# A change to a kernel

A Trainium2 kernel in raw Bass. Each change is traced through the code before it is run; then its result is given, and at the end why.

## The inputs

From the reference program:

~~~python
kernel_name = 'mk_seq_preln_d1_jaxref_r4_d8db09'
~~~

The reference program's inputs, by name, type and shape:

~~~text
L0_attn_x: float32 [8, 1024, 512]
L0_attn_W_to_kv: float32 [128, 512]
L0_attn_W_compress: float32 [64, 128]
L0_attn_ln_gamma: float32 [64]
L0_attn_ln_beta: float32 [64]
L0_attn_W_q_comp: float32 [64, 64]
L0_attn_W_kv_comp: float32 [128, 64]
L0_attn_W_comp2lat: float32 [128, 64]
L0_attn_W_out_res: float32 [512, 128]
L0_attn_b_out_res: float32 [512]
L0_ffn_W1: float32 [2048, 512]
L0_ffn_W2: float32 [512, 2048]
L0_ffn_W3: float32 [2048, 512]
~~~

## The kernel

This version passes the check below. Parts that the changes do not touch are left out, as marked.

~~~python
from contextlib import ExitStack
import numpy as np
import concourse.bass as bass
from concourse import mybir
F32 = mybir.dt.float32
F32R = mybir.dt.float32r
F16 = mybir.dt.float16
BF16 = mybir.dt.bfloat16
I32 = mybir.dt.int32
ALU = mybir.AluOpType
ACT = mybir.ActivationFunctionType
AX = mybir.AxisListType
NC = 16
NH = 16
EPS = 1e-5
WTK, WCT, WQ, WK, WV, WCL, WOR, GB, BIAS, NSM = 0, 512, 576, 640, 704, 832, 896, 1408, 1410, 1922
HAD, IDN, IDD, MSK, NCST = 0, 128, 256, 320, 576
class Program:
    ENG = ("tensor", "vector", "scalar", "gpsimd", "sync")
    def __init__(self, nc, ctx):
        self.nc, self.ctx = nc, ctx
        self.queue = {e: [] for e in self.ENG}
        self.sems, self.count = {}, {}
    def sem(self, name):
        if name not in self.sems:
            self.sems[name] = self.ctx.enter_context(self.nc.semaphore(name))
            self.count[name] = 0
        return self.sems[name]
    def put(self, eng, fn, waits, sem, by=1):
        self.sem(sem)
        self.count[sem] += by
        self.queue[eng].append((fn, [w for w in waits if w is not None], sem, by))
        return sem, self.count[sem]
    def play(self, eng_name, eng):
        seen = {}
        for fn, waits, sem, by in self.queue[eng_name]:
            for s, v in waits:
                if seen.get(s, 0) < v:
                    eng.wait_ge(self.sems[s], v)
                    seen[s] = v
            fn(eng).then_inc(self.sems[sem], by)
def build_kernel(nc, x, xT, w13, w2, small, cst, tab, out):
    with ExitStack() as ctx:
        P = Program(nc, ctx)
        def sb(name, shape, dt):
            return ctx.enter_context(nc.sbuf_tensor(name, shape, dt))
        WA = sb("WA", [128, NH * 2048], F16)
        W2 = sb("W2s", [128, NH, 2, 512], F16)
# ... lines 49 to 51 left out
        hd = sb("hd", [128, 512], F32)
# ... lines 53 to 55 left out
        Q = sb("Q", [128, 512], F32R)
        Kh = sb("Kh", [128, 1024], F32R)
        Kl = sb("Kl", [128, 1024], F32R)
        V = sb("V", [128, 8, 128], F16)
        xraw = sb("xraw", [128, 2, 512], F32)
        xh = sb("xh", [128, 512], F32R)
        xl = sb("xl", [128, 512], F32R)
        VT = sb("VT", [128, 512], F32R)
        xs = sb("xs", [128, 512], F32)
        xnp = sb("xnp", [128, 2, 512], F16)
        PB = sb("PB", [128, 1024], F32)
        Ph = sb("Ph", [128, 1024], F16)
        Pl = sb("Pl", [128, 1024], F16)
        PT = sb("PT", [128, 2, 1024], F16)
        oh = sb("oh", [128, 128], F32R)
        ol = sb("ol", [128, 128], F32R)
        Mh = sb("Mh", [128, 512], F32R)
        Ml = sb("Ml", [128, 512], F32R)
        bb = sb("bb", [128, 512], F32)
        Wc = sb("Wc", [128, 4, 128], F32R)
        Wph = sb("Wph", [128, 4, 128], F32R)
        Wpl = sb("Wpl", [128, 4, 128], F32R)
        cs = sb("cst_s", [128, NCST], F32)
        id16 = sb("id16", [128, 128], F16)
        raw = sb("raw", [128, 2, 1024], F32)
        nhad = sb("nhad", [128, 128], F32)
        st = sb("st", [128, 160], F32)
        sti = sb("sti", [128, 160], I32)
        afs = sb("afs", [128, 80], F32)
        pbias = sb("pbias", [128, 4], F32)
        xTc = xs
        rows = W2[:, :, :, :].rearrange("p a b c -> p (a b c)").bitcast(F32).rearrange("p (h c) -> p h c", h=8)
        wsm = xnT[1][:, :, :, :].rearrange("p a b c -> p (a b c)").bitcast(F32)
        wn = xnT[1][:, :, :, :].rearrange("p a b c -> p (a b c)")
        Fw = WA[:, :].bitcast(F32)
        F0, F1 = Fw[:, 0:8192], Fw[:, 8192:16384]
        XY = ctx.enter_context(nc.psum_tensor("XY", [128, 1024], F32))
        PG = ctx.enter_context(nc.psum_tensor("PG", [128, 512], F32))
        PU = ctx.enter_context(nc.psum_tensor("PU", [128, 512], F32))
        PD = ctx.enter_context(nc.psum_tensor("PD", [128, 4, 512], F32))
        X, Y = XY[:, 0:512], XY[:, 512:1024]
        X16, Y16 = X.bitcast(F16), Y.bitcast(F16)
        had, idn = cs[:, HAD:HAD + 128], cs[:, IDN:IDN + 128]
        idd, msk = cs[:, IDD:IDD + 64], cs[:, MSK:MSK + 256]
        gam, bet = wsm[:, GB:GB + 1], wsm[:, GB + 1:GB + 2]
        def mm(parts, waits, sem="pe"):
            def go(e):
                for o, l, r, a, z in parts:
                    last = e.matmul(o, l, r, start=a, stop=z)
                return last
            return P.put("tensor", go, waits, sem)
        def tr(parts, ident, waits, sem="pe"):
            def go(e):
                for o, i in parts:
                    last = e.transpose(o, i, ident)
                return last
            return P.put("tensor", go, waits, sem)
        def act(o, i, func, waits, sem="act", **kw):
            return P.put("scalar", lambda e: e.activation(o, i, func, **kw), waits, sem)
        def tt(o, a, b, op, waits, sem="dve", eng="vector"):
            return P.put(eng, lambda e: e.tensor_tensor(o, a, b, op), waits, sem)
        def ts(o, a, s1, s2, op0, op1, waits, sem="dve"):
            if op1 is None:
                return P.put("vector", lambda e: e.tensor_scalar(o, a, s1, None, op0), waits, sem)
            return P.put("vector", lambda e: e.tensor_scalar(o, a, s1, s2, op0, op1), waits, sem)
        def stt(o, a, s, b, op0, op1, waits, sem="dve"):
            return P.put("vector", lambda e: e.scalar_tensor_tensor(o, a, s, b, op0, op1), waits, sem)
        def red(o, i, op, waits, sem="dve", **kw):
            return P.put("vector", lambda e: e.tensor_reduce(o, i, AX.X, op, **kw), waits, sem)
        def dma(o, i, waits, sem):
            return P.put("sync", lambda e: e.dma_start(o, i), waits, sem, 16)
        def rsqrt(v, y, t, ti, waits):
            k = ts(ti, v.bitcast(I32), 1, None, ALU.logical_shift_right, None, waits)
# ... lines 129 to 131 left out
            for _ in range(3):
                if one:
                    k = ts(t, y, y, v, ALU.mult, ALU.mult, [k, kv])
                    k = ts(y, t, 1.5, y, ALU.add, ALU.mult, [k])
                else:
                    k = tt(t, y, y, ALU.mult, [k])
                    k = tt(t, t, v, ALU.mult, [k, kv])
                    k = stt(y, t, 1.5, y, ALU.add, ALU.mult, [k])
            return k
        T = {}
        T["Xfree"] = T["Yfree"] = None
        def load_x(n):
            for t in range(4):
                r = (n % 2) * 4 + t
                w = [T["store", n - 2, t]] if n >= 2 else ([T["mx", NH - 1]] if n else [])
                T["x", n, t] = dma(ring[:, r, :], x[(n * 4 + t) * 128:(n * 4 + t + 1) * 128, :], w, f"d_x{r}")
        def xsrc(n, k):
            return (sil, hd)[k - 2][:, :] if n == 0 and k >= 2 else xraw[:, k % 2, :]
        def load_xT(n, k):
            if n == 0:
                T["xT", n, k] = dma(xsrc(n, k), xT[n, :, k, :], [], f"d_xT{k}")
                return
            w = [T["xl", n, k - 2] if k >= 2 else T["xl", n - 1, k + 2 if n > 1 else k]]
            T["xT", n, k] = dma(xraw[:, k % 2, :], xT[n, :, k, :], w, f"d_xT{k % 2}")
        k_sm = dma(wsm[:, 0:NSM], small, [], "d_small")
        for q in range(4):
            load_xT(0, q)
        k_cst = dma(cs[:, :], cst, [], "d_cst")
        for q in range(4):
            T["w2", q] = dma(F1[:, q * 2048:(q + 1) * 2048], w2[:, q * 2048:(q + 1) * 2048], [], f"d_w2{q}")
            if q == 1:
                load_x(0)
                k_tab = [dma(t[:, :], tab[i], [], f"d_tab{i}") for i, t in enumerate((cosT, sinT))]
        k_i16 = act(id16[:, :], idn, ACT.Copy, [k_cst])
        k_nh = act(nhad[:, :], had, ACT.Copy, [k_cst], scale=-1.0)
        R = ring[:, 4:8, :].rearrange("p a b -> p (a b)")
        G, U = PG[:, :], PU[:, :]
        def small_c():
            m1, m2 = st[:, 0:1], st[:, 1:2]
            k1 = red(m1, wsm[:, WTK:WTK + 512], ALU.add, [k_sm])
            k2 = red(m2, wsm[:, WCT:WCT + 64], ALU.add, [k_sm])
            k1 = ts(m1, m1, 1.0 / 512, None, ALU.mult, None, [k1])
            k2 = ts(m2, m2, 1.0 / 64, None, ALU.mult, None, [k2])
            kt = ts(R[:, 0:512], wsm[:, WTK:WTK + 512], m1, None, ALU.subtract, None, [k1])
            kc = ts(R[:, 512:576], wsm[:, WCT:WCT + 64], m2, None, ALU.subtract, None, [k2])
            T["km"] = mm([(G[:, k * 64:(k + 1) * 64], R[:, k * 128:(k + 1) * 128], R[:, 512:576], True, True)
                          for k in range(4)], [kt, kc])
        def small_c2():
            km, xv = T["km"], G[:, 0:256].rearrange("p (k c) -> p k c", k=4)
            kh = act(Wc[:, :, 0:64], xv, ACT.Copy, [km])
            T["Wc"] = tt(Wc[:, :, 64:128], xv, Wc[:, :, 0:64].bitcast(F32), ALU.subtract, [kh])
        def small_p():
            wf = R[:, 576:1088].rearrange("p (i c) -> p i c", i=4)
            wg = R[:, 1088:1600].rearrange("p (i c) -> p i c", i=4)
            for i, base in ((0, WQ), (2, WK)):
                src = wsm[:, base:base + 64]
                for h in range(2):
                    ts(wf[:, i, h * 64:h * 64 + 64], src, 1.0, None, ALU.mult, None, [k_sm])
                    ts(wf[:, i + 1, h * 64:h * 64 + 32], src[:, 32:64], -1.0, None, ALU.mult, None, [k_sm])
                    k = ts(wf[:, i + 1, h * 64 + 32:h * 64 + 64], src[:, 0:32], 1.0, None, ALU.mult, None, [k_sm])
            kb = mm([(U[:, i:i + 1], wf[0:64, i, :], bet[0:64, :], True, True) for i in range(4)], [k])
            T["pbias"] = P.put("vector", lambda e: e.tensor_copy(pbias[:, :], U[:, 0:4]), [kb], "dve")
            kg = ts(wg, wf, gam, None, ALU.mult, None, [k])
            kh = act(Wph[:, :, :], wg, ACT.Copy, [kg])
            T["Wp"] = tt(Wpl[:, :, :], wg, Wph[:, :, :].bitcast(F32), ALU.subtract, [kh])
        def small_m():
            ka = tt(R[:, 0:512], wsm[:, WTK:WTK + 512], wsm[:, WOR:WOR + 512], ALU.add, [k_sm, T["km"]])
            k1 = mm([(U[0:64, :], wsm[:, WCL:WCL + 64], R[:, 0:512], True, True)], [ka, T["pbias"]])
            kt = act(R[0:64, 1088:1600], U[0:64, :], ACT.Copy, [k1, T["Wp"]])
            k2 = mm([(G, wsm[0:64, WV:WV + 128], R[0:64, 1088:1600], True, True)], [kt, T["Wc"]])
            kM = act(R[:, 0:512], G, ACT.Copy, [k2, k1])
            T["m2"] = kM, kt
        def small_m2():
            kM, kt = T["m2"]
            kb = mm([(U, bet[0:64, :].broadcast_to([64, 128]), R[0:64, 0:512], True, True)], [kM, kt])
            kg = ts(R[:, 576:1088], R[:, 0:512], gam, None, ALU.mult, None, [kM])
            kh = act(Mh[:, :], R[:, 576:1088], ACT.Copy, [kg])
            T["bb"] = tt(bb[:, :], U, wsm[:, BIAS:BIAS + 512], ALU.add, [kb])
            T["M"] = tt(Ml[:, :], R[:, 576:1088], Mh[:, :].bitcast(F32), ALU.subtract, [kh])
        def attention(n):
            c, first = n % 2, n == 0
            pos = c * 512
            def stats():
                if n:
                    load_x(n)
            def xstats(ts_):
# ... lines 218 to 222 left out
                for t in ts_:
                    r = (n % 2) * 4 + t
                    k = P.put("vector", lambda e, t=t: e.bn_aggr(st[:, 32 + 2 * t:34 + 2 * t], st[:, 8 + 6 * t:14 + 6 * t]),
                              [T["xs1", n, t]], "dve")
                T["xst", n] = k
                if n:
                    bias(ts_)
            def bias(ts_):
                for t in ts_:
                    r = (n % 2) * 4 + t
                    T["xb", n, t] = tt(ring[:, r, :], ring[:, r, :], bb[:, :], ALU.add,
                                       [T["xs1", n, t], T["bb"]], "pool", "gpsimd")
            def conv(k):
                def go():
                    w = [T["xT", n, k], T["cp", n, k - 1] if k else T.get(("cp", n - 1, 3))]
                    T["xh", n, k] = act(xh[:, :], xsrc(n, k), ACT.Copy, w)
                    T["xl", n, k] = tt(xl[:, :], xsrc(n, k), xh[:, :].bitcast(F32), ALU.subtract,
                                       [T["xh", n, k], w[1]])
                    if n and k < 2:
                        load_xT(n, k + 2)
                return go
            def cproj(k):
                def go():
                    T["cp", n, k] = mm([(X, Wc[:, k, :], xh[:, :], k == 0, False),
                                        (X, Wc[:, k, :], xl[:, :], False, k == 3)],
                                       [T["xl", n, k], T["Wc"]] + ([T.pop("Xfree")] if k == 0 else []))
                return go
            def latent():
                T["cT"] = act(xTc[:, :], X, ACT.Copy, [T["cp", n, 3], T.get("xsfree")])
                T["Xfree"] = T["cT"]
            def latent2():
                T["ct"] = mm([(Y[:, t * 64:t * 64 + 64], xTc[:, t * 128:(t + 1) * 128], idd, True, True)
                              for t in range(4)], [T["cT"], T.pop("Yfree"), k_cst])
                c0 = PB[:, 0:256]
                T["c0"] = T["Yfree"] = act(c0, Y[:, 0:256], ACT.Copy, [T["ct"], T.get("PBfree"), T.get("Ph")])
            def squares():
                c0, c1 = PB[:, 0:256], PB[:, 256:512]
                k = tt(c1, c0, c0, ALU.mult, [T["c0"], T.get("PBfree")])
                T["sq"] = red(st[:, 40:44], c1.rearrange("p (t c) -> p t c", t=4), ALU.add, [k])
            def norm1():
# ... lines 263 to 275 left out
            def vT():
                k = tr([(X16[:, t * 128:(t + 1) * 128], V[:, 4 * c + t, :]) for t in range(4)], id16[:, :],
                       [T["V", n], T.pop("Xfree"), k_i16])
                T["VT"] = act(VT[:, :], X16[:, 0:512], ACT.Copy, [k, T.get("VTfree")], scale=1.0 / 256)
                T["Xfree"] = T["VT"]
            def proj(i):
                def go():
                    T["pj", i] = mm([(X, Wph[:, i, :], VT[:, :], True, False), (X, Wpl[:, i, :], VT[:, :], False, True),
                                     (Y, Wph[:, i + 1, :], VT[:, :], True, False), (Y, Wpl[:, i + 1, :], VT[:, :], False, True)],
                                    [T["VT"], T.pop("Xfree"), T.pop("Yfree"), T["Wp"]])
                    T["VTfree"] = T["pj", i]
                    a, b = PB[:, 0:512], PB[:, 512:1024]
                    ka = stt(a, X, pbias[:, i:i + 1], cosT[:, pos:pos + 512], ALU.add, ALU.mult,
                             [T["pj", i], T["V", n], T.get("rope"), T["pbias"], k_tab[0]])
                    T["Xfree"] = ka
                    kb = stt(b, Y, pbias[:, i + 1:i + 2], sinT[:, pos:pos + 512], ALU.add, ALU.mult,
                             [T["pj", i], T.get("rope"), T.get("PBfree"), k_tab[1]])
                    T["Yfree"] = kb
                    k = tt(a, a, b, ALU.add, [ka, kb])
                    if i == 0:
                        kq = act(Q[:, :], a, ACT.Copy, [k, T.get("Qfree")])
                        T["Q"] = tt(Q[64:128, :], a[64:128, :], Q[64:128, :].bitcast(F32), ALU.subtract, [kq])
                    else:
                        kk = act(Kh[:, pos:pos + 512], a, ACT.Copy, [k, T.get("Qfree")])
                        T["K"] = tt(Kl[:, pos:pos + 512], a, Kh[:, pos:pos + 512].bitcast(F32), ALU.subtract, [kk])
                    T["rope"] = T["Q"] if i == 0 else T["K"]
                return go
            def tile(ti):
                t, ns = ti % 4, ti + 1
                W = max(256, ns * 128)
# ... lines 306 to 323 left out
                def exps():
# ... lines 325 to 331 left out
                    for a in range(0, w, 512):
                        z = min(w, a + 512)
                        T["Ph", a] = T["Ph"] = act(Ph[:, a:z], PB[:, a:z], ACT.Copy, [k, T.get("Tlast")], scale=4096.0)
                def low():
                    w = ns * 128
                    for a in range(0, w, 512):
                        z = min(w, a + 512)
                        T["Pl", a] = T["Pl"] = stt(Pl[:, a:z], PB[:, a:z], 4096.0, Ph[:, a:z], ALU.mult, ALU.subtract,
                                                   [T["Ph", a], T.get("Tlast")])
                    T["PBfree"] = T["Pl"]
                    k = ts(rinv, rsum, float(2 ** 20), None, ALU.mult, None, [T["exp", ti % 2], T.get(("x2", ti % 2))])
                    T["rinv", ti % 2] = P.put("vector", lambda e: e.reciprocal(rinv, rinv), [k], "dve")
                def trans(g):
                    s0, s1 = 4 * g, min(ns, 4 * g + 4)
                    m = s1 - s0
                    k = tr([(Y16[:, (h * m + s) * 128:(h * m + s + 1) * 128], (Ph, Pl)[h][:, (s0 + s) * 128:(s0 + s + 1) * 128])
                            for h in range(2) for s in range(m)], id16[:, :], [T["Pl", 512 * g], T.pop("Yfree")])
                    T["Tlast"] = k
                    k = act(PT[:, g, 0:2 * m * 128], Y16[:, 0:2 * m * 128], ACT.Copy, [k, T.get(("PVg", g))])
                    T["Yfree"] = T["PT", g] = k
# ... lines 352 to 377 left out
                def xtr():
                    T["XT"] = k = tr([(X16[:, (h * 4 + j) * 128:(h * 4 + j + 1) * 128], xnp[:, h, j * 128:(j + 1) * 128])
                                      for h in range(2) for j in range(4)], id16[:, :], [T["xn16"], T.pop("Xfree")])
                    k = act(xnT[n % 2][:, :, :, t * 128:(t + 1) * 128], X16.rearrange("p (h j c) -> p h j c", h=2, j=4),
                            ACT.Copy, [k, T.get(("Uend", n - 2))] + ([T["wt", NH - 1]] if n == 1 else []))
                    T["Xfree"] = T["xn", n, t] = k
# ... lines 384 to 407 left out
        def col0(t, i):
            return st[:, 64 + 4 * t + i:65 + 4 * t + i]
        def scores0(t):
            W, s = max(256, t * 128 + 128), PD[:, t, :]
            q = Q[:, t * 128:(t + 1) * 128]
            T["Qfree"] = k = mm([(s[:, 0:W], q, Kh[:, 0:W], True, False), (s[:, 0:W], q, Kl[:, 0:W], False, True)],
                                [T["Q"], T["K"]])
            d = s[:, t * 128:(t + 1) * 128]
            T["sc0", t] = tt(d, d, msk[:, 0:128], ALU.add, [k])
        def max0(t):
            k = red(col0(t, 1), PD[:, t, 0:t * 128 + 128], ALU.max, [T["sc0", t]])
            T["max0", t] = ts(col0(t, 0), col0(t, 1), -0.125, None, ALU.mult, None, [k])
        def exp0(t):
            w = t * 128 + 128
            T["exp0", t] = P.put("scalar", lambda e: e.activation(
                E0[t], PD[:, t, 0:w], ACT.Exp, bias=col0(t, 0), scale=0.125, accum_out=col0(t, 1)), [T["max0", t], T["rope"]], "act")
        def high0(t):
            T["Ph0", t] = act(H0[t], E0[t], ACT.Copy, [T["exp0", t]], scale=4096.0)
        def low0(t):
            T["Pl0", t] = T["PBfree"] = T["Pl"] = stt(L0[t], E0[t], 4096.0, H0[t], ALU.mult, ALU.subtract, [T["Ph0", t]])
            k = ts(col0(t, 2), col0(t, 1), float(2 ** 20), None, ALU.mult, None, [T["exp0", t]])
            T["rinv0", t] = P.put("vector", lambda e: e.reciprocal(col0(t, 2), col0(t, 2)), [k], "dve")
        def trans0(t):
            m, g, name = t + 1, t % 2, "XY"[t % 2] + "free"
            b = (X16, Y16)[t % 2]
            T["Tlast"] = T["tr0", t] = k = tr([(b[:, (h * m + s) * 128:(h * m + s + 1) * 128], (H0, L0)[h][t][:, s * 128:(s + 1) * 128])
                                               for h in range(2) for s in range(m)], id16[:, :], [T["Pl0", t], T.pop(name)])
            T["PT0", t] = T[name] = act(PT[:, g, 0:2 * m * 128], b[:, 0:2 * m * 128], ACT.Copy, [k, T.get(("PVg", g))])
        def pv0(t):
            m, g, b = t + 1, t % 2, PD[:, t, 0:128]
            parts = [(b, V[:, s, :], PT[:, g, (h * m + s) * 128:(h * m + s + 1) * 128], (s, h) == (0, 0), (s, h) == (m - 1, 1))
                     for s in range(m) for h in range(2)]
            T["PVg", g] = T["PVlast"] = k = mm(parts, [T["PT0", t], T["exp0", t]])
            k = P.put("vector", lambda e: e.tensor_copy(oh[:, :], b), [k, T.get("opm")], "dve")
            T["o"] = tt(ol[:, :], b, oh[:, :].bitcast(F32), ALU.subtract, [k])
        def outp0(t):
            b, xt = PD[:, t, :], ring[:, t, :]
            T["opm"] = k = mm([(b, oh[:, :], Mh[:, :], True, False), (b, oh[:, :], Ml[:, :], False, False),
                               (b, ol[:, :], Mh[:, :], False, True)], [T["o"], T["M"]])
            k = stt(xt, b, col0(t, 2), xt, ALU.mult, ALU.add, [k, T["rinv0", t], T["xb", 0, t]])
            T["x2", t % 2] = k
            T["bn0", t] = P.put("vector", lambda e: e.bn_stats(st[:, 8 + 6 * t:14 + 6 * t], xt), [k], "dve")
        def norm0():
            for t in range(4):
                k = P.put("vector", lambda e, t=t: e.bn_aggr(st[:, 32 + 2 * t:34 + 2 * t], st[:, 8 + 6 * t:14 + 6 * t]),
                          [T["bn0", t]], "dve")
            var = st[:, 32:40].rearrange("p (t c) -> p t c", t=4)[:, :, 1]
            k = ts(st[:, 80:84], var, EPS, None, ALU.add, None, [k])
            k = rsqrt(st[:, 80:84], st[:, 84:88], st[:, 88:92], sti[:, 4:8], [k])
            T["rs0"] = ts(st[:, 84:88], st[:, 84:88], 1024.0, None, ALU.mult, None, [k])
        def xnorm0(t):
            g = t % 2
            f = (xs, hd)[g][:, :]
            p = (xnp[:, :, :], s16.rearrange("p (h c) -> p h c", h=2))[g]
            k = ts(f, ring[:, t, :], st[:, 32 + 2 * t:33 + 2 * t], st[:, 84 + t:85 + t], ALU.subtract, ALU.mult,
                   [T["rs0"], T["xn0", t - 2] if t > 1 else T["ct"]])
            free = T["XT0", t - 2] if t > 1 else T["tr0", 3]
            k = T["xh16"] = act(p[:, 0, :], f, ACT.Copy, [k, free])
            T["xn0", t] = T["xsfree"] = tt(p[:, 1, :], f, p[:, 0, :], ALU.subtract, [k, free])
        def xtr0(t):
            g, name = t % 2, "XY"[t % 2] + "free"
            b = (X16, Y16)[g]
            p = (xnp[:, :, :], s16.rearrange("p (h c) -> p h c", h=2))[g]
            T["XT"] = T["XT0", t] = k = tr([(b[:, (h * 4 + j) * 128:(h * 4 + j + 1) * 128], p[:, h, j * 128:(j + 1) * 128])
                                            for h in range(2) for j in range(4)], id16[:, :], [T["xn0", t], T.pop(name)])
            o, i = xnT[0][:, :, :, t * 128:(t + 1) * 128], b.rearrange("p (h j c) -> p h j c", h=2, j=4)
            if g:
                k = P.put("vector", lambda e: e.tensor_copy(o, i), [k], "dve")
            else:
                k = act(o, i, ACT.Copy, [k])
            T[name] = T["xn", 0, t] = k
        def butterfly(q, s, op):
            eng, sem = ("gpsimd", "pool") if q == 3 else ("vector", "dve")
            a, b = F1[:, q * 2048:(q + 1) * 2048], F0[:, q * 2048:(q + 1) * 2048]
            src, dst = ((a, b), (b, a))[s]
            pat = "p (g two n) -> p two g n" if s == 0 else "p (two g n) -> p two g n"
            u, v = src.rearrange(pat, two=2, n=512), dst.rearrange(pat, two=2, n=512)
            w = [T["w2", q]] if s == 0 else [T["bf", q, 0, 0], T["bf", q, 0, 1]]
            T["bf", q, s, op] = tt(v[:, op], u[:, 0], u[:, 1], (ALU.add, ALU.subtract)[op], w, sem, eng)
        def butterfly3(g, half, op):
            eng, sem = ("gpsimd", "pool") if g and half else ("vector", "dve")
            o = g * 4096 + half * 1024
            w = [T["bf", 2 * g + i, 1, j] for i in range(2) for j in range(2)]
            T["b3", g, half, op] = tt(F0[:, o + 2048 * op:o + 2048 * op + 1024], F1[:, o:o + 1024], F1[:, o + 2048:o + 3072],
                                      (ALU.add, ALU.subtract)[op], w, sem, eng)
        def nload(h):
            T["nl", h] = dma(rows[:, h % 8, :], w13[:, h, :], [T["nm", h - 8]] if h >= 8 else [], f"d_n{h % 8}")
        def norms(h):
            for w in range(2):
                junk = hT[:, h % 2, w, :].bitcast(BF16)
                c = 96 + w * 16 + h
                T["nm", h] = P.put("scalar", lambda e, w=w, junk=junk, c=c: e.activation(
                    junk, rows[:, h % 8, w * 512:(w + 1) * 512], ACT.Square, accum_out=st[:, c:c + 1]),
                    [T["nl", h], T.get(("nm", h - 2))], "act")
            if h < 8:
                nload(h + 8)
        def scales():
            n2, e, s = st[:, 96:128], sti[:, 16:48], sti[:, 48:80]
            k = ts(n2, n2, 1e-30, 1e30, ALU.max, ALU.min, [T["nm", NH - 1]])
            k = ts(e, n2.bitcast(I32), 23, None, ALU.logical_shift_right, None, [k])
            k = ts(e, e, 1.0, None, ALU.add, None, [k])
            ke = ts(e, e, 1, None, ALU.logical_shift_right, None, [k])
            def power(dst, src, mul, add, waits):
                k = ts(s[:, 0:src.shape[1]], src, mul, add, ALU.mult, ALU.add, waits)
                return ts(dst.bitcast(I32), s[:, 0:src.shape[1]], 23, None, ALU.logical_shift_left, None, [k])
            k = power(st[:, 128:160], e, -1.0, 204.0, [ke])
            k = power(afs[:, 0:16], e[:, 0:16], 1.0, 40.0, [k])
            k = power(afs[:, 16:32], e[:, 0:16], -1.0, 172.0, [k])
            k = tt(e[:, 0:16], e[:, 0:16], e[:, 16:32], ALU.add, [k])
            k = power(afs[:, 32:48], e[:, 0:16], 1.0, -5.0, [k])
            T["sc"] = ts(afs[:, 32:48], afs[:, 32:48], float(np.float32(1.0 / np.sqrt(2048))), None, ALU.mult, None, [k])
        def fwht(j):
            b = (PG, PU)[j % 2]
            lo, hi = j % 8, j // 8
            parts = [(b[:, :], (had, nhad[:, :])[hi & q], F0[:, (8 * q + lo) * 512:(8 * q + lo + 1) * 512],
                      q == 0, q == 1) for q in range(2)]
            T["fm", j] = k = mm(parts, [T["b3", g, i, o] for g in range(2) for i in range(2) for o in range(2)] + [T.get(("fe", j - 2)), k_nh, T["bb"], T["M"]])
            T["fe", j] = k = act(F1[:, j * 512:(j + 1) * 512], b[:, :], ACT.Copy, [k])
            junk = ring[:, 4 + j % 2, :]
            T["mx", j] = P.put("scalar", lambda e: e.activation(junk, F1[:, j * 512:(j + 1) * 512], ACT.Square,
                                                               accum_out=afs[:, 48 + j:49 + j]), [k, T.get(("mx", j - 2)), T["bb"], T["M"]], "act")
        def scale2():
            g, e_ = st[:, 4:5], sti[:, 12:13]
            k = tt(afs[:, 48:64], afs[:, 48:64], afs[:, 32:48], ALU.mult, [T["mx", NH - 1], T["sc"]])
            k = tt(afs[:, 48:64], afs[:, 48:64], afs[:, 32:48], ALU.mult, [k])
            k = red(g, afs[:, 48:64], ALU.max, [k])
            k = P.put("gpsimd", lambda e: e.partition_all_reduce(st[:, 5:6], g, 128, bass.bass_isa.ReduceOp.max), [k], "pool")
            k = ts(st[:, 5:6], st[:, 5:6], 1e-30, 1e30, ALU.max, ALU.min, [k])
            k = ts(e_, st[:, 5:6].bitcast(I32), 23, None, ALU.logical_shift_right, None, [k])
            k = ts(e_, e_, 1.0, None, ALU.add, None, [k])
            k = ts(e_, e_, 1, None, ALU.logical_shift_right, None, [k])
            k = ts(sti[:, 13:14], e_, -1.0, 205.0, ALU.mult, ALU.add, [k])
            k = ts(afs[:, 64:65].bitcast(I32), sti[:, 13:14], 23, None, ALU.logical_shift_left, None, [k])
            k = ts(sti[:, 14:15], e_, 1.0, 49.0, ALU.mult, ALU.add, [k])
            ts(afs[:, 65:66].bitcast(I32), sti[:, 14:15], 23, None, ALU.logical_shift_left, None, [k])
            T["s2"] = ts(afs[:, 32:48], afs[:, 32:48], afs[:, 64:65], None, ALU.mult, None, [k])
        def split2(j):
            f = F1[:, j * 512:(j + 1) * 512]
            k = act(W2[:, j, 0, :], f, ACT.Copy, [T["s2"]], scale=afs[:, 32 + j:33 + j])
            T["W2", j] = stt(W2[:, j, 1, :], f, afs[:, 32 + j:33 + j], W2[:, j, 0, :], ALU.mult, ALU.subtract, [k])
        def wload(h):
            T["wl", h] = dma(raw[:, h % 2, :], w13[:, h, :], [T["wn", h - 2]] if h >= 2 else [], f"d_w{h % 2}")
        def wsplit(h):
            b = h % 2
            for w in range(2):
                r = raw[:, b, w * 512:(w + 1) * 512]
                d = wn[:, b * 2048 + w * 1024:b * 2048 + (w + 1) * 1024]
                s1 = st[:, 128 + w * 16 + h:129 + w * 16 + h]
                k = act(d[:, 0:512], r, ACT.Copy, [T["wl", h], T["sc"], T["bb"], T["M"], T["Wp"], T.get(("wt", h - 2))], scale=s1)
                T["wn", h] = stt(d[:, 512:1024], r, s1, d[:, 0:512], ALU.mult, ALU.subtract, [k, T.get(("wt", h - 2))])
        def wtrans(h, w):
            b = h % 2
            free = T["fm", NH - 1] if h < 8 else T["W2", 2 * h - 15]
            T["wt", h] = k = tr([(Y16[:, i * 128:(i + 1) * 128], wn[:, b * 2048 + w * 1024 + i * 128:b * 2048 + w * 1024 + (i + 1) * 128])
                                 for i in range(8)], id16[:, :], [T["wn", h], T.pop("Yfree"), k_i16])
            d = WA[:, h * 2048 + w * 1024:h * 2048 + (w + 1) * 1024]
            if w:
                k = act(d, Y16, ACT.Copy, [k, free])
            else:
                k = P.put("vector", lambda e: e.tensor_copy(d, Y16), [k, free], "dve")
            T["Yfree"] = T["wp", h, w] = k
        def product(bank, n, h, w, waits, sem):
            base = h * 2048 + w * 1024
            parts = []
            for k in range(4):
                wh = WA[:, base + k * 128:base + (k + 1) * 128]
                wl = WA[:, base + 512 + k * 128:base + 512 + (k + 1) * 128]
                xa, xb_ = xnT[n % 2][:, 0, k, :], xnT[n % 2][:, 1, k, :]
                parts += [(bank[:, :], wh, xa, k == 0, False), (bank[:, :], wh, xb_, False, False),
                          (bank[:, :], wl, xa, False, k == 3)]
            return mm(parts, waits, sem)
        def gate(n, h):
            w = [T["xn", n, t] for t in range(4)] + ([T["wp", h, 0]] if n == 0 else [])
            T["G"] = product(PG, n, h, 0, w + [T.get("silu"), T["fe", NH - 2]], "g")
        def silu(h):
            T["silu"] = act(sil[:, :], PG[:, :], ACT.Silu, [T["G"], T.get("hd")], "silu", scale=afs[:, h:h + 1])
        def up(n, h):
            b = h % 2
            T["U"] = product(PU, n, h, 1, [T.get("hd"), T["fe", NH - 1]] + ([T["wp", h, 1]] if n == 0 else []), "u")
            if h == NH - 1:
                T["Uend", n] = T["U"]
            T["hd"] = stt(hd[:, :], PU[:, :], afs[:, 16 + h:17 + h], sil[:, :], ALU.mult, ALU.mult,
                          [T["U"], T["silu"], T.get("hi"), T.get(("lo", 1 - b))], "hd")
        def halves(h):
            b = h % 2
            T["hi"] = act(hT[:, b, 0, :], hd[:, :], ACT.Copy, [T["hd"], T.get(("D", b))], "hi")
            T["lo", b] = tt(hT[:, b, 1, :], hd[:, :], hT[:, b, 0, :], ALU.subtract, [T["hi"], T.get(("D", b))], "lo")
        def down(n, h):
            b = h % 2
            parts = []
            for t in range(4):
                a, z = hT[:, b, 0, t * 128:(t + 1) * 128], hT[:, b, 1, t * 128:(t + 1) * 128]
                parts += [(PD[:, t, :], a, W2[:, h, 0, :], h == 0, False), (PD[:, t, :], a, W2[:, h, 1, :], False, False),
                          (PD[:, t, :], z, W2[:, h, 0, :], False, h == NH - 1)]
            w = [T["lo", b]] + ([T["W2", h]] if n == 0 else []) + ([T["ev", n - 1]] if n and h == 0 else [])
            T["D", b] = mm(parts, w, "d")
        def finish(n):
            for t in range(4):
                r = (n % 2) * 4 + t
                T["ev", n] = stt(ring[:, r, :], PD[:, t, :], afs[:, 65:66], ring[:, r, :], ALU.mult, ALU.add,
                                 [T["D", (NH - 1) % 2]], "ev")
                T["store", n, t] = dma(out[(n * 4 + t) * 128:(n * 4 + t + 1) * 128, :], ring[:, r, :], [T["ev", n]], f"d_o{r}")
        A = attention(0)
        low = [lambda a=(q, s, op): butterfly(*a) for q in (0, 1, 2) for s in range(2) for op in range(2)]
        low += [lambda a=a: butterfly3(*a) for a in ((0, 0, 0), (0, 0, 1), (0, 1, 0), (0, 1, 1), (1, 0, 0), (1, 0, 1))]
        sq = [lambda h=h: norms(h) for h in range(NH)]
        fw = [lambda j=j: fwht(j) for j in range(NH)]
        def some(jobs, count):
            for _ in range(min(count, len(jobs))):
                jobs.pop(0)()
        for h in range(8):
            nload(h)
        for h in range(2):
            wload(h)
        for s_ in range(2):
            for op in range(2):
                butterfly(3, s_, op)
        A["conv0"]()
        small_c()
        small_p()
        small_c2()
        for k in range(4):
            A[f"cproj{k}"]()
            if k < 3:
                A[f"conv{k + 1}"]()
        some(low, 2)
        A["latent"]()
        A["latent2"]()
        some(low, 2)
        A["xstats"](range(4))
        A["squares"]()
        A["norm1"]()
        small_m()
        some(low, 4)
        A["vT"]()
        some(sq, 4)
        A["projK"]()
        small_m2()
        A["projQ"]()
        A["bias"](range(4))
        some(low, 4)
        for op in range(2):
            butterfly3(1, 1, op)
        some(sq, 4)
        for t in range(4):
            scores0(t)
            max0(t)
        some(low, 3)
        for t in range(4):
            exp0(t)
        for t in range(4):
            high0(t)
            low0(t)
        some(low, 3)
        some(sq, 2)
        for t in range(4):
            trans0(t)
            some(fw, 1)
            if t:
                pv0(t - 1)
                outp0(t - 1)
            some(sq, 1)
        pv0(3)
        outp0(3)
        some(fw, 2)
        some(sq, 1)
        norm0()
        some(fw, 2)
        some(sq, 9)
        for t in range(5):
            if t < 4:
                xnorm0(t)
            if t:
                xtr0(t - 1)
            some(fw, 2)
        scales()
        some(fw, 9)
        wsplit(0)
        scale2()
        wtrans(0, 0)
        split2(0)
        wtrans(0, 1)
        wsplit(1)
        split2(1)
        wload(2)
        wload(3)
        wtrans(1, 0)
        wtrans(1, 1)
        assert not low + sq + fw
        load_xT(1, 0)
        load_xT(1, 1)
        for n in range(NC):
            plan = attention(n + 1) if n + 1 < NC else []
            if n + 2 < NC:
                plan.append((40, lambda: (load_xT(n + 2, 0), load_xT(n + 2, 1))))
# ... lines 703 to 716 left out
            def fill():
                nonlocal slot
                while plan and plan[0][0] <= slot:
                    plan.pop(0)[1]()
                slot += 1
# ... lines 722 to 740 left out
        @block.sync
        def _(eng):
            P.play("sync", eng)
            for s, v in ends:
                eng.wait_ge(P.sems[s], v)
        @block.tensor
        def _(eng):
            P.play("tensor", eng)
        @block.vector
        def _(eng):
            P.play("vector", eng)
        @block.scalar
        def _(eng):
            P.play("scalar", eng)
        @block.gpsimd
        def _(eng):
            P.play("gpsimd", eng)
def constants():
    i = np.arange(128)
    bits = np.array([bin(v).count("1") for v in range(128)])
    had = np.where(bits[i[:, None] & i[None, :]] % 2, -1.0, 1.0)
    two = np.concatenate([np.eye(64), np.eye(64)], 0)
    mask = np.where(np.arange(256)[None, :] <= i[:, None], 0.0, -1e30)
    cst = np.concatenate([had, np.eye(128), two, mask], 1).astype(np.float32)
    inv = np.float32(1) / (10000.0 ** (np.arange(0, 64, 2) / 64)).astype(np.float32)
    ang = (np.arange(1024, dtype=np.float32)[:, None] * inv[None, :]).T.astype(np.float64)
    ang = np.concatenate([ang] * 4, 0)
    return cst, np.stack([np.cos(ang), np.sin(ang)]).astype(np.float32)
def kernel(L0_attn_x, L0_attn_W_to_kv, L0_attn_W_compress, L0_attn_ln_gamma, L0_attn_ln_beta, L0_attn_W_q_comp,
# ... lines 770 to 774 left out
    xT = x.reshape(NC, 512, 4, 128).transpose(0, 3, 2, 1)
# ... lines 776 to 790 left out
    aps = {k: nc.dram_tensor(k, v.shape, mybir.dt.from_np(v.dtype), kind="ExternalInput").ap() for k, v in arrays.items()}
    out = nc.dram_tensor("out", (NC * 512, 512), F32, kind="ExternalOutput").ap()
# ... lines 793 to 796 left out
~~~

## The check

Each version is built for the chip and then run in the instruction-level simulator with its race detector on. The run must end, and the outputs must be finite and agree with the reference within bounds. A version can fail by a data race, a semaphore race, a deadlock, NaN or inf, wrong values, a read of memory that it has not written, or a refusal by the build. The simulator fills memory that was never written with NaN and refuses most reads of bytes that still belong to an earlier tile.

## Change 1, to the kernel above

~~~diff
--- before.py
+++ after.py
@@ -78,7 +78,6 @@
         cs = sb("cst_s", [128, NCST], F32)
         id16 = sb("id16", [128, 128], F16)
         raw = sb("raw", [128, 2, 1024], F32)
-        nhad = sb("nhad", [128, 128], F32)
         st = sb("st", [128, 160], F32)
         sti = sb("sti", [128, 160], I32)
         afs = sb("afs", [128, 80], F32)
@@ -143,7 +142,7 @@
         def load_x(n):
             for t in range(4):
                 r = (n % 2) * 4 + t
-                w = [T["store", n - 2, t]] if n >= 2 else ([T["mx", NH - 1]] if n else [])
+                w = [T["store", n - 2, t]] if n >= 2 else ([T["mx"]] if n else [])
                 T["x", n, t] = dma(ring[:, r, :], x[(n * 4 + t) * 128:(n * 4 + t + 1) * 128, :], w, f"d_x{r}")
         def xsrc(n, k):
             return (sil, hd)[k - 2][:, :] if n == 0 and k >= 2 else xraw[:, k % 2, :]
@@ -157,13 +156,11 @@
         for q in range(4):
             load_xT(0, q)
         k_cst = dma(cs[:, :], cst, [], "d_cst")
-        for q in range(4):
+        for q in (3, 0, 2, 1):
             T["w2", q] = dma(F1[:, q * 2048:(q + 1) * 2048], w2[:, q * 2048:(q + 1) * 2048], [], f"d_w2{q}")
-            if q == 1:
+            if q == 0:
                 load_x(0)
                 k_tab = [dma(t[:, :], tab[i], [], f"d_tab{i}") for i, t in enumerate((cosT, sinT))]
-        k_i16 = act(id16[:, :], idn, ACT.Copy, [k_cst])
-        k_nh = act(nhad[:, :], had, ACT.Copy, [k_cst], scale=-1.0)
         R = ring[:, 4:8, :].rearrange("p a b -> p (a b)")
         G, U = PG[:, :], PU[:, :]
         def small_c():
@@ -180,6 +177,8 @@
             km, xv = T["km"], G[:, 0:256].rearrange("p (k c) -> p k c", k=4)
             kh = act(Wc[:, :, 0:64], xv, ACT.Copy, [km])
             T["Wc"] = tt(Wc[:, :, 64:128], xv, Wc[:, :, 0:64].bitcast(F32), ALU.subtract, [kh])
+        def small_i():
+            return act(id16[:, :], idn, ACT.Copy, [k_cst])
         def small_p():
             wf = R[:, 576:1088].rearrange("p (i c) -> p i c", i=4)
             wg = R[:, 1088:1600].rearrange("p (i c) -> p i c", i=4)
@@ -232,19 +231,21 @@
                     r = (n % 2) * 4 + t
                     T["xb", n, t] = tt(ring[:, r, :], ring[:, r, :], bb[:, :], ALU.add,
                                        [T["xs1", n, t], T["bb"]], "pool", "gpsimd")
+            def xparts(k):
+                return (Kh[:, 512:1024], Kl[:, 512:1024]) if first and k % 2 else (xh[:, :], xl[:, :])
             def conv(k):
                 def go():
-                    w = [T["xT", n, k], T["cp", n, k - 1] if k else T.get(("cp", n - 1, 3))]
-                    T["xh", n, k] = act(xh[:, :], xsrc(n, k), ACT.Copy, w)
-                    T["xl", n, k] = tt(xl[:, :], xsrc(n, k), xh[:, :].bitcast(F32), ALU.subtract,
-                                       [T["xh", n, k], w[1]])
+                    h, l = xparts(k)
+                    free = T.get(("cp", n, k - 2)) if first else T["cp", n, k - 1] if k else T["cp", n - 1, 3]
+                    T["xh", n, k] = act(h, xsrc(n, k), ACT.Copy, [T["xT", n, k], free])
+                    T["xl", n, k] = tt(l, xsrc(n, k), h.bitcast(F32), ALU.subtract, [T["xh", n, k], free])
                     if n and k < 2:
                         load_xT(n, k + 2)
                 return go
             def cproj(k):
                 def go():
-                    T["cp", n, k] = mm([(X, Wc[:, k, :], xh[:, :], k == 0, False),
-                                        (X, Wc[:, k, :], xl[:, :], False, k == 3)],
+                    T["cp", n, k] = mm([(X, Wc[:, k, :], xparts(k)[0], k == 0, False),
+                                        (X, Wc[:, k, :], xparts(k)[1], False, k == 3)],
                                        [T["xl", n, k], T["Wc"]] + ([T.pop("Xfree")] if k == 0 else []))
                 return go
             def latent():
@@ -433,17 +434,20 @@
             T["Tlast"] = T["tr0", t] = k = tr([(b[:, (h * m + s) * 128:(h * m + s + 1) * 128], (H0, L0)[h][t][:, s * 128:(s + 1) * 128])
                                                for h in range(2) for s in range(m)], id16[:, :], [T["Pl0", t], T.pop(name)])
             T["PT0", t] = T[name] = act(PT[:, g, 0:2 * m * 128], b[:, 0:2 * m * 128], ACT.Copy, [k, T.get(("PVg", g))])
+        O0 = ((oh[:, :], ol[:, :]), (VT[:, 0:128], VT[:, 128:256]))
         def pv0(t):
             m, g, b = t + 1, t % 2, PD[:, t, 0:128]
+            h, l = O0[g]
             parts = [(b, V[:, s, :], PT[:, g, (h * m + s) * 128:(h * m + s + 1) * 128], (s, h) == (0, 0), (s, h) == (m - 1, 1))
                      for s in range(m) for h in range(2)]
             T["PVg", g] = T["PVlast"] = k = mm(parts, [T["PT0", t], T["exp0", t]])
-            k = P.put("vector", lambda e: e.tensor_copy(oh[:, :], b), [k, T.get("opm")], "dve")
-            T["o"] = tt(ol[:, :], b, oh[:, :].bitcast(F32), ALU.subtract, [k])
+            k = P.put("vector", lambda e: e.tensor_copy(h, b), [k, T.get(("op0", t - 2)), T["VTfree"]], "dve")
+            T["o", t] = tt(l, b, h.bitcast(F32), ALU.subtract, [k])
         def outp0(t):
             b, xt = PD[:, t, :], ring[:, t, :]
-            T["opm"] = k = mm([(b, oh[:, :], Mh[:, :], True, False), (b, oh[:, :], Ml[:, :], False, False),
-                               (b, ol[:, :], Mh[:, :], False, True)], [T["o"], T["M"]])
+            h, l = O0[t % 2]
+            T["opm"] = T["op0", t] = k = mm([(b, h, Mh[:, :], True, False), (b, h, Ml[:, :], False, False),
+                                             (b, l, Mh[:, :], False, True)], [T["o", t], T["M"]])
             k = stt(xt, b, col0(t, 2), xt, ALU.mult, ALU.add, [k, T["rinv0", t], T["xb", 0, t]])
             T["x2", t % 2] = k
             T["bn0", t] = P.put("vector", lambda e: e.bn_stats(st[:, 8 + 6 * t:14 + 6 * t], xt), [k], "dve")
@@ -477,7 +481,7 @@
                 k = act(o, i, ACT.Copy, [k])
             T[name] = T["xn", 0, t] = k
         def butterfly(q, s, op):
-            eng, sem = ("gpsimd", "pool") if q == 3 else ("vector", "dve")
+            eng, sem = ("gpsimd", "pool") if q > 1 else ("vector", "dve")
             a, b = F1[:, q * 2048:(q + 1) * 2048], F0[:, q * 2048:(q + 1) * 2048]
             src, dst = ((a, b), (b, a))[s]
             pat = "p (g two n) -> p two g n" if s == 0 else "p (two g n) -> p two g n"
@@ -485,11 +489,17 @@
             w = [T["w2", q]] if s == 0 else [T["bf", q, 0, 0], T["bf", q, 0, 1]]
             T["bf", q, s, op] = tt(v[:, op], u[:, 0], u[:, 1], (ALU.add, ALU.subtract)[op], w, sem, eng)
         def butterfly3(g, half, op):
-            eng, sem = ("gpsimd", "pool") if g and half else ("vector", "dve")
+            eng, sem = ("gpsimd", "pool") if g else ("vector", "dve")
             o = g * 4096 + half * 1024
             w = [T["bf", 2 * g + i, 1, j] for i in range(2) for j in range(2)]
             T["b3", g, half, op] = tt(F0[:, o + 2048 * op:o + 2048 * op + 1024], F1[:, o:o + 1024], F1[:, o + 2048:o + 3072],
                                       (ALU.add, ALU.subtract)[op], w, sem, eng)
+        def butterfly4(i, op):
+            eng, sem = ("gpsimd", "pool") if i < 2 else ("vector", "dve")
+            o = i * 1024
+            w = [T["b3", g, i % 2, i // 2] for g in range(2)] + [T["b3", op, i % 2, j] for j in range(2)]
+            T["b4", i, op] = tt(F1[:, o + 4096 * op:o + 4096 * op + 1024], F0[:, o:o + 1024], F0[:, o + 4096:o + 5120],
+                                (ALU.add, ALU.subtract)[op], w, sem, eng)
         def nload(h):
             T["nl", h] = dma(rows[:, h % 8, :], w13[:, h, :], [T["nm", h - 8]] if h >= 8 else [], f"d_n{h % 8}")
         def norms(h):
@@ -518,17 +528,15 @@
             T["sc"] = ts(afs[:, 32:48], afs[:, 32:48], float(np.float32(1.0 / np.sqrt(2048))), None, ALU.mult, None, [k])
         def fwht(j):
             b = (PG, PU)[j % 2]
-            lo, hi = j % 8, j // 8
-            parts = [(b[:, :], (had, nhad[:, :])[hi & q], F0[:, (8 * q + lo) * 512:(8 * q + lo + 1) * 512],
-                      q == 0, q == 1) for q in range(2)]
-            T["fm", j] = k = mm(parts, [T["b3", g, i, o] for g in range(2) for i in range(2) for o in range(2)] + [T.get(("fe", j - 2)), k_nh, T["bb"], T["M"]])
-            T["fe", j] = k = act(F1[:, j * 512:(j + 1) * 512], b[:, :], ACT.Copy, [k])
+            T["fm", j] = k = mm([(b[:, :], had, F1[:, j * 512:(j + 1) * 512], True, True)],
+                                [T["b4", j % 8 // 2, j // 8], T.get(("bank", j % 2)), T["bb"], T["M"]])
+            T["bank", j % 2] = k = act(F1[:, j * 512:(j + 1) * 512], b[:, :], ACT.Copy, [k])
             junk = ring[:, 4 + j % 2, :]
-            T["mx", j] = P.put("scalar", lambda e: e.activation(junk, F1[:, j * 512:(j + 1) * 512], ACT.Square,
-                                                               accum_out=afs[:, 48 + j:49 + j]), [k, T.get(("mx", j - 2)), T["bb"], T["M"]], "act")
+            T["mx", j % 2] = T["mx"] = P.put("scalar", lambda e: e.activation(junk, F1[:, j * 512:(j + 1) * 512], ACT.Square,
+                                                               accum_out=afs[:, 48 + j:49 + j]), [k, T.get(("mx", j % 2)), T["bb"], T["M"]], "act")
         def scale2():
             g, e_ = st[:, 4:5], sti[:, 12:13]
-            k = tt(afs[:, 48:64], afs[:, 48:64], afs[:, 32:48], ALU.mult, [T["mx", NH - 1], T["sc"]])
+            k = tt(afs[:, 48:64], afs[:, 48:64], afs[:, 32:48], ALU.mult, [T["mx"], T["sc"]])
             k = tt(afs[:, 48:64], afs[:, 48:64], afs[:, 32:48], ALU.mult, [k])
             k = red(g, afs[:, 48:64], ALU.max, [k])
             k = P.put("gpsimd", lambda e: e.partition_all_reduce(st[:, 5:6], g, 128, bass.bass_isa.ReduceOp.max), [k], "pool")
@@ -557,14 +565,14 @@
                 T["wn", h] = stt(d[:, 512:1024], r, s1, d[:, 0:512], ALU.mult, ALU.subtract, [k, T.get(("wt", h - 2))])
         def wtrans(h, w):
             b = h % 2
-            free = T["fm", NH - 1] if h < 8 else T["W2", 2 * h - 15]
+            free = [T["b4", i, op] for i in range(4) for op in range(2)] if h < 8 else [T["W2", 2 * h - 15]]
             T["wt", h] = k = tr([(Y16[:, i * 128:(i + 1) * 128], wn[:, b * 2048 + w * 1024 + i * 128:b * 2048 + w * 1024 + (i + 1) * 128])
                                  for i in range(8)], id16[:, :], [T["wn", h], T.pop("Yfree"), k_i16])
             d = WA[:, h * 2048 + w * 1024:h * 2048 + (w + 1) * 1024]
             if w:
-                k = act(d, Y16, ACT.Copy, [k, free])
+                k = act(d, Y16, ACT.Copy, [k] + free)
             else:
-                k = P.put("vector", lambda e: e.tensor_copy(d, Y16), [k, free], "dve")
+                k = P.put("vector", lambda e: e.tensor_copy(d, Y16), [k] + free, "dve")
             T["Yfree"] = T["wp", h, w] = k
         def product(bank, n, h, w, waits, sem):
             base = h * 2048 + w * 1024
@@ -578,12 +586,12 @@
             return mm(parts, waits, sem)
         def gate(n, h):
             w = [T["xn", n, t] for t in range(4)] + ([T["wp", h, 0]] if n == 0 else [])
-            T["G"] = product(PG, n, h, 0, w + [T.get("silu"), T["fe", NH - 2]], "g")
+            T["G"] = product(PG, n, h, 0, w + [T.get("silu"), T["bank", 0]], "g")
         def silu(h):
             T["silu"] = act(sil[:, :], PG[:, :], ACT.Silu, [T["G"], T.get("hd")], "silu", scale=afs[:, h:h + 1])
         def up(n, h):
             b = h % 2
-            T["U"] = product(PU, n, h, 1, [T.get("hd"), T["fe", NH - 1]] + ([T["wp", h, 1]] if n == 0 else []), "u")
+            T["U"] = product(PU, n, h, 1, [T.get("hd"), T["bank", 1]] + ([T["wp", h, 1]] if n == 0 else []), "u")
             if h == NH - 1:
                 T["Uend", n] = T["U"]
             T["hd"] = stt(hd[:, :], PU[:, :], afs[:, 16 + h:17 + h], sil[:, :], ALU.mult, ALU.mult,
@@ -608,10 +616,11 @@
                                  [T["D", (NH - 1) % 2]], "ev")
                 T["store", n, t] = dma(out[(n * 4 + t) * 128:(n * 4 + t + 1) * 128, :], ring[:, r, :], [T["ev", n]], f"d_o{r}")
         A = attention(0)
-        low = [lambda a=(q, s, op): butterfly(*a) for q in (0, 1, 2) for s in range(2) for op in range(2)]
-        low += [lambda a=a: butterfly3(*a) for a in ((0, 0, 0), (0, 0, 1), (0, 1, 0), (0, 1, 1), (1, 0, 0), (1, 0, 1))]
+        low = [lambda a=(q, s, op): butterfly(*a) for q in (0, 1) for s in range(2) for op in range(2)]
+        low += [lambda a=(0, i, op): butterfly3(*a) for i in range(2) for op in range(2)]
+        low += [lambda a=(i, op): butterfly4(*a) for i in (2, 3) for op in range(2)]
         sq = [lambda h=h: norms(h) for h in range(NH)]
-        fw = [lambda j=j: fwht(j) for j in range(NH)]
+        fw = [lambda j=j: fwht(j) for j in (4, 5, 6, 7, 12, 13, 14, 15, 0, 1, 2, 3, 8, 9, 10, 11)]
         def some(jobs, count):
             for _ in range(min(count, len(jobs))):
                 jobs.pop(0)()
@@ -619,75 +628,85 @@
             nload(h)
         for h in range(2):
             wload(h)
-        for s_ in range(2):
-            for op in range(2):
-                butterfly(3, s_, op)
+        for q in (3, 2):
+            for s_ in range(2):
+                for op in range(2):
+                    butterfly(q, s_, op)
+        small_c()
         A["conv0"]()
-        small_c()
+        small_c2()
+        A["conv1"]()
+        A["cproj0"]()
+        A["conv2"]()
+        A["cproj1"]()
         small_p()
-        small_c2()
-        for k in range(4):
-            A[f"cproj{k}"]()
-            if k < 3:
-                A[f"conv{k + 1}"]()
-        some(low, 2)
+        A["conv3"]()
+        A["cproj2"]()
+        A["cproj3"]()
+        k_i16 = small_i()
         A["latent"]()
+        some(low, 1)
         A["latent2"]()
-        some(low, 2)
         A["xstats"](range(4))
         A["squares"]()
         A["norm1"]()
         small_m()
-        some(low, 4)
+        some(low, 3)
         A["vT"]()
         some(sq, 4)
         A["projK"]()
         small_m2()
+        some(low, 1)
         A["projQ"]()
+        for i in range(2):
+            for op in range(2):
+                butterfly3(1, i, op)
         A["bias"](range(4))
-        some(low, 4)
-        for op in range(2):
-            butterfly3(1, 1, op)
-        some(sq, 4)
+        some(sq, 3)
+        some(low, 3)
         for t in range(4):
             scores0(t)
             max0(t)
-        some(low, 3)
+        some(low, 4)
+        for i in range(2):
+            for op in range(2):
+                butterfly4(i, op)
+        some(low, 1)
         for t in range(4):
             exp0(t)
         for t in range(4):
             high0(t)
             low0(t)
-        some(low, 3)
-        some(sq, 2)
-        for t in range(4):
-            trans0(t)
-            some(fw, 1)
-            if t:
+        some(low, 2)
+        some(sq, 1)
+        for t in range(6):
+            if t < 4:
+                trans0(t)
+            if 0 < t < 5:
                 pv0(t - 1)
-                outp0(t - 1)
+            some(low, 1)
+            if t > 1:
+                outp0(t - 2)
             some(sq, 1)
-        pv0(3)
-        outp0(3)
-        some(fw, 2)
-        some(sq, 1)
         norm0()
-        some(fw, 2)
-        some(sq, 9)
+        some(low, 9)
         for t in range(5):
             if t < 4:
                 xnorm0(t)
             if t:
                 xtr0(t - 1)
             some(fw, 2)
+            some(sq, 1)
+        some(sq, 9)
         scales()
-        some(fw, 9)
         wsplit(0)
+        some(fw, 2)
+        wtrans(0, 0)
+        wtrans(0, 1)
+        some(fw, 4)
         scale2()
-        wtrans(0, 0)
+        wsplit(1)
         split2(0)
-        wtrans(0, 1)
-        wsplit(1)
         split2(1)
         wload(2)
         wload(3)
~~~

### Trace

1. Hunks, in order.
   - `nhad` and `k_nh` go. `load_x(1)` waits on `T["mx"]`. The w2 DMAs run in order 3, 0, 2, 1. The `id16` write moves into `small_i`.
   - `conv`/`cproj` of attention 0 use the upper halves of `Kh`, `Kl` for odd k.
   - `pv0`/`outp0` alternate `oh`, `ol` with `VT[:, 0:256]`.
   - Butterflies q = 2, 3 and `butterfly3(1, ...)` go to gpsimd. `butterfly4` is new, F0 to F1.
   - `fwht` is one in-place matmul over F1 with banks PG/PU. The keys become `"bank"` and `"mx"`.
   - `wtrans` waits on all eight `b4`. `gate`/`up` wait on `"bank"`.
   - The prologue is reordered, with the `trans0`/`pv0`/`outp0` loop pipelined.

2. Are all new keys set before they are read? Every wait is a value that `put` returned earlier in emission, so a wait can only name an instruction emitted earlier. Each engine's queue follows emission order, which excludes a cycle. What can go wrong is a KeyError, an old key, or a key read with `get` that is not yet set: `get` gives None, `put` drops it, and no wait is made. `k_i16` is a closure variable, assigned before `vT`, its first reader. `T.pop("Xfree")` in cproj0 finds the initial None.

3. Job counts. `low` has 8+4+4 = 16 jobs. The calls take 1, 3, 1, 3 (8, all of bf 0/1), then 4 (12, all of `butterfly3(0, ...)`), then 1, 2 and 1 in the loop: 16. `butterfly4(0..1)` comes after job 12 and after the explicit `butterfly3(1, ...)`, so its `b3` keys exist. `sq`: 4+3+1+6 = 14, then 2 in the xnorm loop: 16. `fw`: 5×2+2+4 = 16. The assert `not low + sq + fw` holds. The first fwht comes after job 16, so every `b4` exists.

4. Does `butterfly4` read the right blocks? `b3(g, half, op)` writes F0 at 4096g+1024half+2048op. Block i at 1024i therefore has half = i%2, op = i//2, and the wait list has exactly `T["b3", g, i % 2, i // 2]` for both g. Trip i=3, op=1: reads F0 at 3072 and 7168, writes F1 at 7168. F1 at 7168 is read by `b3(1, 1, j)`, at its `o + 2048`, and both are in `T["b3", op, i % 2, j]`. Trip i=0, op=0 writes F1[0:1024], read by `b3(0, 0, j)`: waited. The stage-two butterfly writes of F1 lie before those b3. Mixed dve/pool producers appear with their own semaphores, and the same-engine gpsimd pairs also carry a `pool` wait, which covers the Trainium skill's GPSIMD warning that program order alone does not order the Q7 cores. Closed.

5. Is the math unchanged? The old output was had·F0[lo] plus or minus had·F0[8+lo], minus only for hi=1, q=1. The new F1[j] holds the sum for j<8 and the difference for j≥8, then had once. Equal up to fp32 rounding. For j=13, `T["b4", 2, 1]` writes F1 at 6144..7168, which is blocks 12 and 13. Right.

6. In-place `fwht`. The ACT copy to F1[j] waits on the matmul that read it. The next use of the same bank waits on `T["bank", j % 2]`; the order 4,5,6,7,12,... alternates parity. The first use of PG/PU waits on `bb` and `M`; M follows `kM`, which read G. Does `had` still have a wait on its DMA? `k_nh` was the visible one. `latent2` puts `k_cst` on the tensor queue earlier, and a wait in that queue precedes all later fwht matmuls. Closed. `msk` on vector: `sc0` waits on a PE count later than that wait, so it is ordered too.

7. Junk and `mx`. All `mx` run on ACT with one semaphore; the last issued is j=11, emitted before `scale2`, and `T["mx"]` is that count, covering all 16. `load_x(1)` uses the same. For `gate`/`up` the last banks are j=10 and j=11: all earlier evacuations lie below those counts.

8. `wtrans(0, ...)` now runs before the last four fwht. It writes WA columns 0..2047 in fp16, F0[0:1024]. fwht no longer reads F0; its last readers are the eight b4, all in `free`. For h≥8 block h lies on F1 blocks 2h-16 and 2h-15, with `T["W2", 2 * h - 15]` in a list. Closed.

9. `wsplit(0)` writes `wn`, which shares bytes with `wsm`. Its waits name `bb`, `M`, `Wp`, `sc`, so the readers of gamma, beta and weights are done. `small_c2` before `small_p`: R columns 0:576 and 576:1600 are disjoint, G and U are separate banks. `small_m` writes R[0:512] after `km`, G after `T["Wc"]`, U after `pbias`.

10. `conv`. conv0 has xh/xl free. conv1 uses Kh/Kl 512:1024, untouched so far. conv2 waits on `cp 0`, emitted just before; conv3 waits on `cp 1`. The readers use `xparts(k)` with the same parity. Attention 0 writes K only in 0:512 and `scores0` reads at most 0:512. Attention 1 conv0 waits on `T["cp", 0, 3]`, which follows cp2 on PE. Its K write waits on later PE work. dtype stays F32R throughout.

11. `VT` as the odd tile's halves. In `pv0` the comprehension's `h` is local to it, so the lambda keeps the AP. The copy waits on `T["VTfree"]`, the projQ matmul, the last reader. pv0(2), emitted at t=3, waits on op0(0), emitted at t=2; pv0(3) at t=4 on op0(1) from t=3. The next write of VT, in attention 1, waits on `VTfree`, which names only a projection. Is outp0(3) covered? That ACT also waits on its own transpose `k`, issued on PE after outp0(3); per the Trainium skill matmuls complete in program order. Closed.

12. Pipelined loop. trans0(2) writes PT slot 0 after `PVg 0` from pv0(0) at t=1; trans0(3) after pv0(1) at t=2. `trans0` pops and restores `Xfree`/`Yfree`. PD[t] is one bank per t: exp0 read, pv0 write, vector reads, outp0 write, each with its wait. `T["o", t]` is set in pv0 one trip before outp0(t).

13. Left out: the definitions of `E0`, `H0`, `L0`, `s16`, `ring`, `hT`, and parts of tile/outp. Whether one of them shares bytes with VT is not shown. The `T["o"]` of the later tiles is also in unseen lines.

14. Space shrinks by 512 bytes per partition. New gpsimd operands are all SBUF fp32, so no PSUM rule is met.

15. Weighing: no printed line shows a fault. The riskiest access is the reuse of `VT` by `pv0`, closed by `T["VTfree"]` and by the later PE transpose; next is the in-place F1 of `butterfly4`, closed by `T["b3", op, i % 2, j]`. What doubt is left lies in the unseen aliases. The forecast is a pass.

Verdict before the run: it passes the check (chance of passing: 88 in 100).

### Result

The version passed the check.

## Why change 1 passed

A near version failed with a data race:

~~~text
PsumBankConflict: PSUM bank conflict (core 0): PE WRITE(PG) and the earlier Activation READ(PG) both use PSUM bank 2, partitions 0-31, and nothing orders them: the earlier instruction is Activation instruction #65 and engine PE is only synchronized with Activation instructions through #63.
Prior Instruction I-20419 : ACT Activation wait:S[pe]>=33 out=[dt.float32@WA_set+11264:[[16384, 128], [1, 512]]] in=[dt.float32@PG_set:[[512, 128], [1, 512]], 0, 1, 0] func=ActivationFunctionType.Copy  update:S[act]++1
[cut]
~~~

From that version to this one (the hunks that bear on the fault; one other is left out):

~~~diff
--- before.py
+++ after.py
@@ -530,12 +530,12 @@
             b = (PG, PU)[j % 2]
             T["fm", j] = k = mm([(b[:, :], had, F1[:, j * 512:(j + 1) * 512], True, True)],
-                                [T["b4", j % 8 // 2, j // 8], T.get(("fe", j - 2)), T["bb"], T["M"]])
-            T["fe", j] = k = act(F1[:, j * 512:(j + 1) * 512], b[:, :], ACT.Copy, [k])
+                                [T["b4", j % 8 // 2, j // 8], T.get(("bank", j % 2)), T["bb"], T["M"]])
+            T["bank", j % 2] = k = act(F1[:, j * 512:(j + 1) * 512], b[:, :], ACT.Copy, [k])
             junk = ring[:, 4 + j % 2, :]
-            T["mx", j] = P.put("scalar", lambda e: e.activation(junk, F1[:, j * 512:(j + 1) * 512], ACT.Square,
-                                                               accum_out=afs[:, 48 + j:49 + j]), [k, T.get(("mx", j - 2)), T["bb"], T["M"]], "act")
+            T["mx", j % 2] = T["mx"] = P.put("scalar", lambda e: e.activation(junk, F1[:, j * 512:(j + 1) * 512], ACT.Square,
+                                                               accum_out=afs[:, 48 + j:49 + j]), [k, T.get(("mx", j % 2)), T["bb"], T["M"]], "act")
         def scale2():
             g, e_ = st[:, 4:5], sti[:, 12:13]
-            k = tt(afs[:, 48:64], afs[:, 48:64], afs[:, 32:48], ALU.mult, [T["mx", NH - 1], T["sc"]])
+            k = tt(afs[:, 48:64], afs[:, 48:64], afs[:, 32:48], ALU.mult, [T["mx"], T["sc"]])
             k = tt(afs[:, 48:64], afs[:, 48:64], afs[:, 32:48], ALU.mult, [k])
             k = red(g, afs[:, 48:64], ALU.max, [k])
@@ -587,10 +587,10 @@
         def gate(n, h):
             w = [T["xn", n, t] for t in range(4)] + ([T["wp", h, 0]] if n == 0 else [])
-            T["G"] = product(PG, n, h, 0, w + [T.get("silu"), T["fe", NH - 2]], "g")
+            T["G"] = product(PG, n, h, 0, w + [T.get("silu"), T["bank", 0]], "g")
         def silu(h):
             T["silu"] = act(sil[:, :], PG[:, :], ACT.Silu, [T["G"], T.get("hd")], "silu", scale=afs[:, h:h + 1])
         def up(n, h):
             b = h % 2
-            T["U"] = product(PU, n, h, 1, [T.get("hd"), T["fe", NH - 1]] + ([T["wp", h, 1]] if n == 0 else []), "u")
+            T["U"] = product(PU, n, h, 1, [T.get("hd"), T["bank", 1]] + ([T["wp", h, 1]] if n == 0 else []), "u")
             if h == NH - 1:
                 T["Uend", n] = T["U"]
~~~

The riskiest place was the reuse of PG and PU under the new `fwht` order 4, 5, 6, 7, 12, 13, 14, 15, 0, 1, 2, 3, 8, 9, 10, 11. Each matmul must wait for the last ACT copy out of its bank. The passing code records that copy per bank, in `T["bank", j % 2]`, so the job's number no longer matters.

The near version asked for `T.get(("fe", j - 2))`. At j = 12 that is `("fe", 10)`, not yet set, so `get` gives None, `put` drops it, and no wait on the copy of j = 6 is made. The message fits: the ACT output `WA_set+11264` is 8192 + 3072, F1 block 6, read from PG. Its writer is most likely the matmul of j = 12, the next user of PG. PE was synchronized only through Activation instruction #63, and the copy is #65.

`gate` had the same weakness: `T["fe", NH - 2]` is j = 14, while the last PG copy is j = 10. `T["bank", 0]` names that one. Whether the old `gate` wait would have raced is not run.

The rule comes from the message: two engines on one PSUM bank and partitions must be ordered. The Trainium skill's PSUM page says the same for the chip, per bank and quadrant.

The trace in hindsight. Step 6 decided it: "The next use of the same bank waits on `T["bank", j % 2]`" together with the alternating parity. Step 7 closed the tail, with j=10 and j=11 as the last copies. The recounts of steps 3, 4, 5, 8 and 14 hold: 16 low, 16 sq and 16 fw jobs, F1 at 7168, 512 bytes less.

Step 15 ranked `VT` as riskiest, but the near version broke at the bank waits, which step 6 had closed. Step 13 rested on left-out lines: aliases of `E0`, `H0`, `L0`, `s16` and later uses of `T["o"]`. The pass settles those for the simulator only.

To carry over. When jobs that share alternating PSUM banks are reordered, look up each wait keyed by job number minus two, including those read with `get`, and check that it names the last evacuation of that bank in the new order, at the order's jumps and for the users after the last job.
